# A change to a kernel

A Trainium2 kernel in Tile. Each change is traced through the code before it is run; then its result is given, and at the end why.

## The inputs

From the reference program:

~~~python
kernel_name = 'mk_seq_preln_d1_jaxref_r8_61decb'
_drawn_inputs = setup_inputs
def setup_inputs(seed: int=0):
    np.random.seed(seed)
    _w = jnp.asarray
    def _L0_attn_setup():
        import jax, jax.numpy as jnp
        import numpy as np
        import math
        NH, NKV, D = (32, 8, 128)
        def _alibi_slopes(n):
            cp2 = 2 ** math.floor(math.log2(n))
            base = 2.0 ** (-8.0 / cp2)
            slopes = base ** np.arange(1, cp2 + 1, dtype=np.float32)
            if cp2 != n:
                extra_base = 2.0 ** (-4.0 / cp2)
                extra = extra_base ** np.arange(1, 1 + 2 * (n - cp2), 2, dtype=np.float32)
                slopes = np.concatenate([slopes, extra])
            return slopes.astype(np.float32)
        key = jax.random.key(seed)
        k1, k2, k3 = jax.random.split(key, 3)
        B, S, H = (4, 128, 512)
        qkv_out = NH * D + 2 * NKV * D
        return {'hidden_states': jax.random.normal(k1, (B, S, H), jnp.float32) * 0.02, 'w_qkv': jax.random.normal(k2, (H, qkv_out), jnp.float32) * 0.02, 'w_o': jax.random.normal(k3, (NH * D, H), jnp.float32) * 0.02}
    _L0_attn_in = _L0_attn_setup()
    def _L0_ffn_setup():
        import jax, jax.numpy as jnp
        import numpy as np
        IN_F = 512
        OUT_F = 512
        N_CLUSTERS = 64
        THRESHOLD = 0.01
        TEMPERATURE = 0.1
        BATCH, SEQ = (4, 256)
        key = jax.random.key(seed)
        k1, k2, k3, k4, k5 = jax.random.split(key, 5)
        s = 1.0 / np.sqrt(IN_F)
        return {'input': jax.random.normal(k1, (BATCH, SEQ, IN_F), dtype=jnp.float32), 'weight': jax.random.normal(k2, (OUT_F, IN_F), dtype=jnp.float32) * s, 'bias': jax.random.uniform(k3, (OUT_F,), dtype=jnp.float32, minval=-s, maxval=s), 'centroids': jax.random.normal(k4, (N_CLUSTERS, IN_F), dtype=jnp.float32) * s, 'assignments': jax.random.randint(k5, (OUT_F,), 0, N_CLUSTERS, dtype=jnp.int32)}
    _L0_ffn_in = _L0_ffn_setup()
    _d = {'L0_attn_hidden_states': _L0_attn_in['hidden_states'], 'L0_attn_w_qkv': _L0_attn_in['w_qkv'], 'L0_attn_w_o': _L0_attn_in['w_o'], 'L0_ffn_weight': _L0_ffn_in['weight'], 'L0_ffn_bias': _L0_ffn_in['bias'], 'L0_ffn_centroids': _L0_ffn_in['centroids'], 'L0_ffn_assignments': _L0_ffn_in['assignments']}
    _x0 = _d['L0_attn_hidden_states']
    _d['L0_attn_hidden_states'] = jax.random.normal(jax.random.fold_in(jax.random.key(seed), 1), (8, 256, 512), dtype=_x0.dtype)
    del _x0
    return _d
def setup_inputs(seed=0):
    import zlib
    import numpy as np
    out = dict(_drawn_inputs(seed))
    spreads = {}
    factors = {'L0_ffn_bias': 3.354}
    for name, (base, spread) in spreads.items():
        noise = np.random.default_rng([zlib.crc32(name.encode()), seed]).standard_normal(out[name].shape)
        drawn = base * np.exp(spread * noise) if base else spread * noise
        out[name] = jnp.asarray(drawn.astype(out[name].dtype))
    for name, factor in factors.items():
        out[name] = (out[name] * factor).astype(out[name].dtype)
    return out
~~~

## The kernel

This version passes the check below.

~~~python
import math
from contextlib import ExitStack
import numpy as np
import concourse.bass as bass
import concourse.bacc as bacc
import concourse.tile as tile
from concourse import mybir
from concourse.bass import ts
from concourse.bass_utils import run_bass_kernel_spmd
from concourse.masks import make_identity
from concourse._compat import with_exitstack
F32 = mybir.dt.float32
I32 = mybir.dt.int32
AF = mybir.ActivationFunctionType
ALU = mybir.AluOpType
AX = mybir.AxisListType
PSUM = bass.MemoryType.PSUM
B, S, H = 8, 256, 512
NH, NKV, D = 32, 8, 128
G = NH // NKV
NCL = 64
P = 128
NC_H = H // P
PT_TOK = 2 * S
NPAIR = B // 2
TPP = PT_TOK // P
NT = B * S // P
EPS = 1e-5
THRESHOLD = 0.01
TEMPERATURE = 0.1
MASKED = 3.0e38
X2_BUFS = 8
def alibi_slopes(n):
    base = 2.0 ** (-8.0 / n)
    return [float(s) for s in base ** np.arange(1, n + 1, dtype=np.float32)]
def sqrt_distances():
    k = np.arange(P)[:, None]
    q = np.arange(S)[None, :]
    d = np.where(q >= k, np.sqrt(np.maximum(q - k, 0).astype(np.float32)), np.float32(MASKED))
    return np.ascontiguousarray(d.astype(np.float32))
@with_exitstack
def block_kernel(
    ctx: ExitStack,
    tc: tile.TileContext,
    x: bass.AP,
    w_qkv: bass.AP,
    w_o: bass.AP,
    w_ffn_t: bass.AP,
    ffn_bias: bass.AP,
    centroids_t: bass.AP,
    assignments: bass.AP,
    dist: bass.AP,
    out: bass.AP,
):
    nc = tc.nc
    xf = x.flatten_outer_dims()
    of = out.flatten_outer_dims()
    slopes = alibi_slopes(NH)
    ctx.enter_context(tc.manual_schedule())
    const = ctx.enter_context(tc.tile_pool(name="const", bufs=1))
    wpool = ctx.enter_context(tc.tile_pool(name="w", bufs=1))
    work = ctx.enter_context(tc.tile_pool(name="work", bufs=1))
    small = ctx.enter_context(tc.tile_pool(name="small", bufs=4))
    dram = ctx.enter_context(tc.tile_pool(name="dram", bufs=4, space=bass.MemoryType.DRAM))
    p_acc = ctx.enter_context(tc.tile_pool(name="p_acc", bufs=3, space=PSUM))
    p_long = ctx.enter_context(tc.tile_pool(name="p_long", bufs=1, space=PSUM))
    p_sc = ctx.enter_context(tc.tile_pool(name="p_sc", bufs=2, space=PSUM))
    p_tp = ctx.enter_context(tc.tile_pool(name="p_tp", bufs=1, space=PSUM))
    x2_hbm = [dram.tile([PT_TOK, H], F32, tag=f"x2_hbm{p}", name=f"x2_hbm{p}", bufs=1) for p in range(NPAIR - 2)]
    y_hbm = [dram.tile([PT_TOK, H], F32, tag=f"y_hbm{p}", name=f"y_hbm{p}", bufs=1) for p in range(NPAIR - 2)]
    alibi_hbm = [dram.tile([P, G * S], F32, tag=f"al_hbm{kv}", name=f"al_hbm{kv}", bufs=1) for kv in range(NKV)]
    sub = ALU.subtract
    gp, ve = nc.gpsimd.tensor_tensor, nc.vector.tensor_tensor
    def a_side(raw, s1, s2, s4):
        return dict(A11=raw[0], A12=raw[1], A21=raw[2], A22=raw[3], S1=s1, S2=s2, S3=raw[2], S4=s4)
    def b_side(raw, t1, t2, t4):
        return dict(B11=raw[0], B12=raw[1], B21=raw[2], B22=raw[3], T1=t1, T2=t2, T3=raw[1], T4=t4)
    def a_sums(tt, a, which="S1 S2 S3 S4"):
        for s in which.split():
            if callable(a[s]):
                a[s] = a[s]()
            if s == "S1":
                tt(a["S1"], a["A21"], a["A22"], ALU.add)
            elif s == "S2":
                tt(a["S2"], a["S1"], a["A11"], sub)
            elif s == "S3":
                tt(a["S3"], a["A11"], a["A21"], sub)
            else:
                tt(a["S4"], a["A12"], a["S2"], sub)
    def b_sums(tt, b, which="T1 T2 T3 T4"):
        for s in which.split():
            if callable(b[s]):
                b[s] = b[s]()
            if s == "T1":
                tt(b["T1"], b["B12"], b["B11"], sub)
            elif s == "T2":
                tt(b["T2"], b["B22"], b["T1"], sub)
            elif s == "T3":
                tt(b["T3"], b["B22"], b["B12"], sub)
            else:
                tt(b["T4"], b["B21"], b["T2"], sub)
    FACTORS = {1: ("A11", "B11"), 2: ("A12", "B21"), 3: ("S4", "B22"), 4: ("A22", "T4"),
               5: ("S1", "T1"), 6: ("S2", "T2"), 7: ("S3", "T3")}
    def strassen(name, tag, a, b, pairs, c, n):
        ps = {}
        def product(i, bank, first):
            mms = pairs(a[FACTORS[i][0]], b[FACTORS[i][1]])
            for j, (cols, lhsT, rhs) in enumerate(mms):
                nc.tensor.matmul(bank[:, cols], lhsT=lhsT, rhs=rhs, start=first and j == 0,
                                 stop=j == len(mms) - 1, skip_group_check=True)
        def like(bank, x):
            return bank[:, :n] if len(x.shape) == 2 else bank[:, :n].rearrange("p (e t) -> p e t", e=x.shape[1])
        def step(i):
            if i in (1, 5):
                pool, t = (p_long, tag) if i == 1 else (p_acc, "acc")
                ps[i] = pool.tile([P, 512], F32, tag=t, name=f"ps_{name}{'ac'[i == 5]}")
            if i in (1, 6, 7, 4):
                product(i, ps[1], i == 1)
                x = c[{1: 0, 6: 1, 7: 3, 4: 2}[i]]
                nc.scalar.copy(x, like(ps[1], x))
            elif i == 2:
                bank = p_acc.tile([P, 512], F32, tag="acc", name=f"ps_{name}b")
                product(2, bank, True)
                nc.vector.tensor_add(c[0], c[0], like(bank, c[0]))
            elif i == 5:
                product(5, ps[5], True)
                nc.vector.tensor_add(c[3], c[3], like(ps[5], c[3]))
            else:
                product(3, ps[5], False)
                nc.vector.tensor_add(c[1], c[1], like(ps[5], c[1]))
        return step
    x2 = {}
    def load_x2(t):
        x2[t] = work.tile([P, H], F32, tag="x2", name=f"x2_{t}", bufs=X2_BUFS)
        nc.sync.dma_start(x2[t], xf[ts(t, P), :])
    xn_sb = {}
    wv, wk, wq, wo = {}, {}, {}, {}
    HH = H // 2
    def load_wv(p, half, behind=None):
        w = wpool.tile([P, NC_H, 512], F32, tag="wv", name="wv")
        if behind is not None:
            nc.gpsimd.tensor_copy(w[:, 0, :1], behind[:, 0, :1])
        nc.sync.dma_start(
            w, w_qkv[:, (NH + NKV) * D + half * 512 : (NH + NKV) * D + (half + 1) * 512]
            .rearrange("(c p) n -> p c n", p=P))
        wv[p, half] = [w[:, 2 * k : 2 * k + 2, ts(m, HH)] for m in range(2) for k in range(2)]
    def load_w_ffn():
        w = wpool.tile([P, NC_H, H], F32, tag="wv", name="w_ffn")
        nc.sync.dma_start(w, w_ffn_t.rearrange("(c p) n -> p c n", p=P))
        return w
    def load_wk(p, j):
        w = wpool.tile([P, NC_H, 2 * D], F32, tag="wk", name="wk")
        nc.sync.dma_start(
            w, w_qkv[:, (NH + 2 * j) * D : (NH + 2 * j + 2) * D].rearrange("(c p) n -> p c n", p=P))
        wk[p, j] = [w[:, 2 * k : 2 * k + 2, ts(m, D)] for m in range(2) for k in range(2)]
    def sum_weights(tt, blocks, at, n, which="S1 S2 S3 S4"):
        s = wpool.tile([P, 3, 2, n], F32, tag="e_t", name="e_t")
        blocks[at] = a_side(blocks[at], *(s[:, j] for j in range(3)))
        a_sums(tt, blocks[at], which)
    def load_wq(g):
        kv = g % NKV
        w = wpool.tile([P, NC_H, G * D], F32, tag="wq", name="wq", bufs=2)
        nc.sync.dma_start(
            w, w_qkv[:, kv * G * D : (kv + 1) * G * D].rearrange("(c p) n -> p c n", p=P))
        v = w.rearrange("p (k c) (e m d) -> p k c e m d", k=2, e=2, m=2)
        s = [lambda n=n, b=b: wpool.tile([P, 2, 2, D], F32, tag=f"wq_{n}", name=f"wq_{n}", bufs=b)
             for n, b in (("s1", 2), ("s2", 1), ("s4", 1))]
        wq[g] = a_side([v[:, k, :, :, m, :] for m in range(2) for k in range(2)], *s)
    def load_wo(g):
        kv = g % NKV
        w = wpool.tile([P, 2, 2, 2, HH], F32, tag="wo", name="wo", bufs=2)
        nc.sync.dma_start(
            w.rearrange("p e k n c -> p (e k) (n c)"),
            w_o[kv * G * D : (kv + 1) * G * D, :].rearrange("(h p) n -> p h n", p=P))
        t = [lambda n=n, b=b: wpool.tile([P, 2, HH], F32, tag=f"wo_{n}", name=f"wo_{n}", bufs=b)
             for n, b in (("t1", 2), ("t2", 1), ("t4", 1))]
        wo[g] = b_side([w[:, :, k, n, :] for k in range(2) for n in range(2)], *t)
    for i in range(TPP):
        load_x2(i)
    load_wk(0, 0)
    load_wq(0)
    eps = const.tile([P, 1], F32, name="eps")
    nc.gpsimd.memset(eps, EPS)
    ones = const.tile([P, P], F32, name="ones")
    nc.gpsimd.memset(ones, 1.0)
    ident = const.tile([P, P], F32, name="ident")
    make_identity(nc, ident)
    dist_sb = const.tile([P, S], F32, name="dist_sb")
    nc.gpsimd.dma_start(dist_sb, dist)
    hits_any = const.tile([P, NCL], F32, name="hits_any")
    nc.vector.memset(hits_any, 0.0)
    cent = const.tile([P, NC_H, NCL], F32, name="cent")
    bias_bc = const.tile([P, H], F32, name="bias_bc")
    def norm_stats(*tiles):
        n = len(tiles)
        mv = small.tile([P, 2, 2], F32, tag="mv", name="mv", bufs=2)[:, :n]
        for j, t in enumerate(tiles):
            stats = small.tile([P, 6], F32, tag="stats", name=f"stats_{t}")
            nc.vector.bn_stats(stats, x2[t])
            nc.vector.bn_aggr(mv[:, j], stats)
        return mv, tiles
    def norm_root(found):
        mv, tiles = found
        rstd = small.tile([P, 2], F32, tag="rstd", name="rstd", bufs=2)[:, : len(tiles)]
        nc.scalar.activation(rstd, mv[:, :, 1], AF.Sqrt, bias=eps)
        return mv, tiles, rstd
    def norm_scale(found):
        mv, tiles, rstd = found
        nc.vector.reciprocal(rstd, rstd)
        shift = small.tile([P, 2], F32, tag="shift", name="shift", bufs=2)[:, : len(tiles)]
        nc.vector.scalar_tensor_tensor(shift, mv[:, :, 0], -1.0, rstd, ALU.mult, ALU.mult)
        return tiles, rstd, shift
    def norm_write(found, tags=("xn", "xn")):
        tiles, rstd, shift = found
        for j, t in enumerate(tiles):
            xn = xn_sb[t] = work.tile([P, H], F32, tag=tags[j], name=f"xn_{t}", bufs=2)
            nc.scalar.activation(xn, x2[t], AF.Identity, bias=shift[:, j : j + 1], scale=rstd[:, j : j + 1])
    def normalise(found, tags=("xn", "xn")):
        norm_write(norm_scale(norm_root(found)), tags)
    def transpose_into(dst, xn, t, tp=None, copy=nc.scalar.copy):
        if tp is None:
            tp = p_tp.tile([P, 512], F32, tag="tp", name=f"tpx_{t}")
        for c in range(NC_H):
            nc.tensor.transpose(tp[:, ts(c, P)], xn[:, ts(c, P)], ident)
        copy(dst, tp.rearrange("p (c q) -> p c q", c=NC_H))
    xT = {}
    xB = {}
    def norm_tile(p, i, **kw):
        if i == 0:
            xT[p] = work.tile([P, NC_H, PT_TOK], F32, tag="xT", name="xT", bufs=2)
        t = p * TPP + i
        transpose_into(xT[p][:, :, ts(i, P)], xn_sb[t], t, **kw)
    def sum_x(p, which):
        if p in xB:
            b_sums(ve, xB[p], which)
            return
        s = work.tile([P, 3, 2, S], F32, tag="xT_t", name="xT_t")
        xB[p] = b_side([xT[p][:, 2 * k : 2 * k + 2, ts(n, S)] for k in range(2) for n in range(2)],
                       *(s[:, j] for j in range(3)))
        b_sums(ve, xB[p], which)
    kT_sb, qT_sb, v_sb = {}, {}, {}
    def project_v(p, half, i):
        if i == 0:
            v_sb[p, half] = work.tile([P, TPP, 512], F32, tag="v", name="v", bufs=2)
        v = v_sb[p, half]
        return strassen("v", "aw", wv[p, half], xB[p],
                        lambda w, x: [(slice(0, HH), x[:, c, ts(i, P)], w[:, c, :]) for c in range(2)],
                        [v[:, n * 2 + i, ts(m, HH)] for m in range(2) for n in range(2)], HH)
    def project_k(p, j):
        kT = kT_sb[p, j] = work.tile([P, 2, PT_TOK], F32, tag="kT", name="kT", bufs=2)
        return strassen("k", "aw", wk[p, j], xB[p],
                        lambda w, x: [(slice(0, S), w[:, c, :], x[:, c, :]) for c in range(2)],
                        [kT[:, m, ts(n, S)] for m in range(2) for n in range(2)], S)
    def project_q(g):
        qT = qT_sb[g] = work.tile([P, G, PT_TOK], F32, tag="qT", name="qT", bufs=2)
        v = qT.rearrange("p (e m) t -> p e m t", m=2)
        return strassen("q", "aq", wq[g], xB[g // NKV],
                        lambda w, x: [(ts(e, S), w[:, c, e, :], x[:, c, :]) for e in range(2) for c in range(2)],
                        [v[:, :, m, ts(n, S)] for m in range(2) for n in range(2)], 512)
    bias_sb = {}
    def alibi_bias(g):
        p, kv = divmod(g, NKV)
        t = bias_sb[g] = work.tile([P, G, S], F32, tag="alibi", name="alibi", bufs=2)
        if p == 0:
            for h in range(G):
                nc.gpsimd.tensor_scalar(t[:, h, :], dist_sb, -slopes[kv * G + h], None, ALU.mult)
            nc.sync.dma_start(alibi_hbm[kv], t.rearrange("p h q -> p (h q)"))
        else:
            nc.sync.dma_start(t.rearrange("p h q -> p (h q)"), alibi_hbm[kv])
    K0, K1 = G * S, G * P
    J0, J1 = K0 // 32, K1 // 32
    s_sb, inv_sb, bc_sb = {}, {}, {}
    def scores(u, i):
        g, bb = divmod(u, 2)
        qT, kT = qT_sb[g], kT_sb[g // NKV, g % NKV // 2][:, g % 2, :]
        t0 = bb * S
        bias = bias_sb[g]
        if i == 0:
            s_sb[u] = work.tile([P, K0 + K1], F32, tag="s", name="s", bufs=3)
        s = s_sb[u]
        sc = p_sc.tile([P, 512], F32, tag="sc", name="sc")
        if i < 2:
            hh = 2 * i
            nc.tensor.matmul(sc, lhsT=kT[:, t0 : t0 + P], rhs=qT[:, hh : hh + 2, t0 : t0 + S],
                             start=True, stop=True)
            nc.vector.scalar_tensor_tensor(
                s[:, hh * S : (hh + 2) * S], sc, D ** -0.5,
                bias[:, hh : hh + 2, :].rearrange("p h q -> p (h q)"), ALU.mult, ALU.add)
        else:
            nc.tensor.matmul(sc, lhsT=kT[:, t0 + P : t0 + S], rhs=qT[:, :, t0 + P : t0 + S],
                             start=True, stop=True)
            nc.vector.scalar_tensor_tensor(
                s[:, K0:].rearrange("p (h q) -> p h q", h=G), sc.rearrange("p (h q) -> p h q", h=G),
                D ** -0.5, bias[:, :, :P], ALU.mult, ALU.add)
    def over_keys(s, r, which, op):
        a, b = which * J0, 2 * J0 + which * J1
        first, second = r[:, a : a + J0], r[:, b : b + J1]
        nc.vector.tensor_reduce(first, s[:, :K0].rearrange("p (j q) -> p j q", q=32), AX.X, op, apply_transpose=True)
        nc.vector.tensor_reduce(second, s[:, K0:].rearrange("p (j q) -> p j q", q=32), AX.X, op, apply_transpose=True)
        late = first.rearrange("p (h i) -> p h i", h=G)[:, :, 4:8]
        nc.vector.tensor_tensor(late, late, second.rearrange("p (h i) -> p h i", h=G), op)
    def over_quadrants(u, r, has_max, has_sum):
        lo, hi = (0 if has_max else J0), (2 * J0 if has_sum else J0)
        tp = p_tp.tile([P, 512], F32, tag="tp", name="tp_r")
        nc.tensor.transpose(tp[:hi, :P], r[:, :hi], ident)
        row = small.tile([2 * J0, 32], F32, tag="row", name="row", bufs=2)
        for on, a, op in ((has_max, 0, ALU.max), (has_sum, J0, ALU.add)):
            if on:
                nc.vector.tensor_reduce(row[a : a + J0], tp[a : a + J0, :P].rearrange("j (c q) -> j q c", q=32),
                                        AX.X, op)
        if has_sum:
            nc.vector.reciprocal(row[J0:], row[J0:])
        hbm = dram.tile([2 * J0, 32], F32, tag="row_hbm", name="row_hbm")
        nc.sync.dma_start(hbm[lo:hi], row[lo:hi])
        for on, i in ((has_max, 0), (has_sum, 1)):
            if on:
                if i == 0 or u == 0:
                    bc_sb[u] = work.tile([P, 2, G, S], F32, tag="bc", name="bc")
                to = bc_sb[min(u, NU - 1)][:, i if u < NU else 0]
                if i == 1:
                    inv_sb[u - 1] = to
                nc.sync.dma_start(to.rearrange("p h q -> p (h q)"),
                                  hbm[ts(i, J0)].rearrange("j q -> (j q)").partition_broadcast(P))
    def subtract_max(u, i):
        s, mx = s_sb[u], bc_sb[u][:, 0]
        if i == 0:
            k0 = s[:, :K0].rearrange("p (h q) -> p h q", h=G)
            gp(k0, k0, mx, sub)
        else:
            k1 = s[:, K0:].rearrange("p (h q) -> p h q", h=G)
            ve(k1, k1, mx[:, :, P:], sub)
    o_sb = {}
    def attend(u, e):
        g, bb = divmod(u, 2)
        p, kv = divmod(g, NKV)
        v = v_sb[p, kv // 4]
        vc = ts(kv % 4, D)
        i0 = bb * 2
        pT, inv = s_sb[u], inv_sb[u]
        if e == 0:
            oT = work.tile([P, 2, 2, 2, P], F32, tag="oT", name="oT")
            o_s = work.tile([P, 3, 2, P], F32, tag="o_s", name="o_s")
            o_sb[u] = oT, a_side([oT[:, :, k, m, :] for m in range(2) for k in range(2)],
                                 *(o_s[:, j] for j in range(3)))
        oT = o_sb[u][0]
        hh = 2 * e
        av = p_acc.tile([P, 512], F32, tag="acc", name="av")
        av3 = av.rearrange("p (h q) -> p h q", h=2)
        nc.tensor.matmul(av, lhsT=v[:, i0, vc], rhs=pT[:, hh * S : (hh + 2) * S], start=True, stop=False)
        nc.tensor.matmul(av3[:, :, P:S], lhsT=v[:, i0 + 1, vc],
                         rhs=pT[:, K0 + hh * P : K0 + (hh + 2) * P].rearrange("p (h q) -> p h q", h=2),
                         start=False, stop=True)
        ve(oT[:, e].rearrange("p k m q -> p k (m q)"), av3, inv[:, hh : hh + 2, :], ALU.mult)
    late_adds = []
    def project_out(u):
        direct = u == NU - 1
        g, bb = divmod(u, 2)
        a, b = o_sb[u][1], wo[g]
        t = g // NKV * TPP + bb * 2
        c11, c12, c21, c22 = (x2[t + m][:, ts(n, HH)] for m in range(2) for n in range(2))
        snap = None if direct else work.tile([P, 3, HH], F32, tag="snap", name="snap")
        ps = {}
        def product(i, bank, first):
            x, y = a[FACTORS[i][0]], b[FACTORS[i][1]]
            for e in range(2):
                nc.tensor.matmul(bank[:, :HH], lhsT=x[:, e, :], rhs=y[:, e, :], start=first and e == 0,
                                 stop=e == 1, skip_group_check=True)
        def step(i):
            if i in (1, 6, 7, 4):
                if i == 1:
                    ps[1] = p_long.tile([P, 512], F32, tag="aw", name="ps_oa")
                product(i, ps[1], i == 1)
                if i == 4:
                    nc.vector.tensor_add(c21, c21, ps[1][:, :HH])
                else:
                    j, c = {1: (0, c11), 6: (1, c12), 7: (2, c22)}[i]
                    if direct:
                        nc.vector.tensor_add(c, c, ps[1][:, :HH])
                        return
                    nc.scalar.copy(snap[:, j], ps[1][:, :HH])
                    late_adds.append((c, snap[:, j]))
            elif i == 2:
                bank = p_acc.tile([P, 512], F32, tag="acc", name="ps_ob")
                product(2, bank, True)
                nc.vector.tensor_add(c11, c11, bank[:, :HH])
            else:
                if i == 5:
                    ps[5] = p_acc.tile([P, 512], F32, tag="acc", name="ps_oc")
                product(i, ps[5], i == 5)
                c = c22 if i == 5 else c12
                nc.vector.tensor_add(c, c, ps[5][:, :HH])
        return step
    def flush_adds():
        for c, s in late_adds:
            gp(c, c, s, ALU.add)
        late_adds.clear()
    y_sb, xnT_sb, stores = {}, {}, []
    def ffn_transpose(t, tag="xnT", **kw):
        xnT_sb[t] = work.tile([P, NC_H, P], F32, tag=tag, name=f"xnT_{tag}")
        transpose_into(xnT_sb[t], xn_sb[t], t, **kw)
    ffn_sb = {}
    SPLIT = (1, 2, 3)
    def ffn_logits_product(t):
        xnT = xnT_sb[t]
        lg = p_sc.tile([P, 512], F32, tag="sc", name="lg")
        for c in range(NC_H):
            nc.tensor.matmul(lg[:, :NCL], lhsT=xnT[:, c, :], rhs=cent[:, c, :],
                             start=c == 0, stop=c == NC_H - 1)
        ffn_sb[t] = lg
    def ffn_max(t):
        lg = ffn_sb[t]
        nmax = small.tile([P, 1], F32, tag="cmax", name="cmax")
        nc.vector.tensor_reduce(nmax, lg[:, :NCL], AX.X, ALU.max, negate=True)
        nc.vector.tensor_scalar(nmax, nmax, 1.0 / TEMPERATURE, None, ALU.mult)
        ffn_sb[t] = lg, nmax
    def ffn_logits(t):
        ffn_logits_product(t)
        ffn_max(t)
    def ffn_exp(t):
        lg, nmax = ffn_sb[t]
        e = small.tile([P, NCL], F32, tag="e", name="e", bufs=3)
        esum = small.tile([P, 1], F32, tag="esum", name="esum")
        nc.scalar.activation(e, lg[:, :NCL], AF.Exp, bias=nmax, scale=1.0 / TEMPERATURE, accum_out=esum)
        ffn_sb[t] = e, esum
    def ffn_dense(t, w_ffn):
        xnT = xnT_sb[t]
        ps = p_acc.tile([P, 512], F32, tag="acc", name="ps_f")
        for c in range(NC_H):
            nc.tensor.matmul(ps, lhsT=xnT[:, c, :], rhs=w_ffn[:, c, :],
                             start=c == 0, stop=c == NC_H - 1)
        y_sb[t] = ps
    def ffn_bias_add(t, y=None):
        if y is None:
            y = work.tile([P, H], F32, tag="y", name="y", bufs=2)
        nc.vector.tensor_add(y, y_sb[t], bias_bc)
        y_sb[t] = y
    def ffn_hits(t):
        e, esum = ffn_sb[t]
        nc.vector.reciprocal(esum, esum)
        nc.vector.tensor_scalar(e, e, esum, THRESHOLD, ALU.mult, ALU.is_gt)
        nc.vector.tensor_tensor(hits_any, hits_any, e, ALU.max)
    def ffn_qsel(t):
        qsel = small.tile([P, 1], F32, tag="qsel", name="qsel")
        nc.vector.tensor_reduce(qsel, ffn_sb[t][0], AX.X, ALU.max)
        ffn_sb[t] = qsel
    def ffn_end(t):
        p, i = divmod(t, TPP)
        y, qsel = y_sb[t], ffn_sb[t]
        if t in SPLIT:
            nc.vector.tensor_scalar(y, y, qsel, None, ALU.mult)
        else:
            nc.vector.scalar_tensor_tensor(y, y, qsel, x2[t], ALU.mult, ALU.add)
        if p < NPAIR - 2:
            stores.append((y_hbm[p][ts(i, P), :], y))
            stores.append((x2_hbm[p][ts(i, P), :], x2[t]))
    NG = NPAIR * NKV
    NU = 2 * NG
    SPP = 2 * NKV
    onehot = const.tile([NCL, H], F32, name="onehot")
    def load_assignments():
        asg = work.tile([NCL, H], I32, tag="y", name="asg", bufs=2)
        nc.sync.dma_start(asg, assignments.partition_broadcast(NCL))
        return asg
    def onehot_of_columns(asg):
        wrap = work.tile([NCL, H], F32, tag="y", name="wrap", bufs=2)
        nc.vector.tensor_copy(onehot, asg)
        nc.vector.tensor_scalar(wrap, onehot, 0.0, float(NCL), ALU.is_lt, ALU.mult)
        nc.vector.tensor_add(onehot, onehot, wrap)
        nc.vector.tensor_scalar(onehot, onehot, 0.0, float(NCL - 1), ALU.max, ALU.min)
        cid_i = const.tile([NCL, 1], I32, name="cid_i")
        nc.gpsimd.iota(cid_i, pattern=[[0, 1]], base=0, channel_multiplier=1)
        cid = const.tile([NCL, 1], F32, name="cid")
        nc.vector.tensor_copy(cid, cid_i)
        nc.vector.tensor_scalar(onehot, onehot, cid, None, ALU.is_equal)
    warm = small.tile([P, 1], F32, tag="qsel", name="warm")
    nc.scalar.activation(warm, eps, AF.Sqrt)
    tp1 = p_sc.tile([P, 512], F32, tag="sc", name="tpx_1")
    tp2 = p_sc.tile([P, 512], F32, tag="sc", name="tpx_2")
    for i in range(14):
        nc.tensor.matmul(tp1[:, :P], lhsT=ones, rhs=ones, start=True, stop=True)
    found01 = norm_stats(0, 1)
    normalise(found01)
    found23 = norm_stats(2, 3)
    norm_tile(0, 0)
    sum_x(0, "")
    found23 = norm_root(found23)
    norm_tile(0, 1, tp=tp1, copy=nc.vector.tensor_copy)
    norm_write(norm_scale(found23), tags=("y", "y"))
    alibi_bias(0)
    sum_weights(gp, wk, (0, 0), D, "S1")
    load_wv(0, 0, wk[0, 0]["S1"])
    a_sums(gp, wk[0, 0], "S2 S3 S4")
    a_sums(gp, wq[0], "S1 S2")
    load_wq(1)
    load_wo(0)
    nc.sync.dma_start(cent, centroids_t.rearrange("(c p) n -> p c n", p=P))
    nc.sync.dma_start(bias_bc, ffn_bias.partition_broadcast(P))
    k, q = project_k(0, 0), project_q(0)
    k(1)
    norm_tile(0, 2, tp=tp2, copy=nc.vector.tensor_copy)
    norm_tile(0, 3)
    k(2)
    sum_x(0, "T1 T2 T3 T4")
    a_sums(gp, wq[0], "S3 S4")
    q(1), q(2), k(6), k(7), k(5), k(4), k(3)
    sum_weights(ve, wv, (0, 0), HH)
    q(6), q(7), q(5), q(4), q(3)
    a_sums(gp, wq[1], "S1 S2 S3")
    w_ffn = None
    y_late = None
    back = []
    last = NT - TPP
    first_late = last - TPP
    found = None
    for u in range(NU + 2):
        g, bb = divmod(u, 2)
        p, kv = divmod(g, NKV)
        slot = u % SPP
        own, old, out_ = u < NU, 0 < u <= NU, u >= 2
        more_q, more_p = own and g + 1 < NG, own and p + 1 < NPAIR
        r = small.tile([P, 2 * (J0 + J1)], F32, tag="r", name="r", bufs=2) if own or old else None
        nothing = lambda i: None
        if own:
            scores(u, 0)
            scores(u, 1)
        flush_adds()
        if bb == 0 and g >= 1:
            b_sums(gp, wo[g - 1], "T2 T4")
        if 0 < u < NU:
            subtract_max(u - 1, 0)
        e, qq = nothing, nothing
        if own and slot in (0, 1, 8, 9):
            e = project_v(p, slot // 8, bb)
        elif own and slot in (3, 7, 11):
            e = project_k(p, (slot + 1) // 4)
        elif more_p and slot == 15:
            e = project_k(p + 1, 0)
        if more_q:
            if bb == 0:
                q = project_q(g + 1)
            qq = q
        ww = {}
        def w(*steps):
            for i in steps:
                if out_:
                    if i == 1:
                        ww[0] = project_out(u - 2)
                    ww[0](i)
        t_ffn = None
        if own and 3 <= slot < 7 and 0 < p < NPAIR - 1:
            t_ffn = (p - 1) * TPP + slot - 3
        if u >= NU - 2:
            t_ffn = first_late + u - (NU - 2)
        def f(part):
            if t_ffn is not None:
                if part == 0:
                    ffn_transpose(t_ffn)
                elif part == 1:
                    ffn_logits(t_ffn)
                    ffn_exp(t_ffn)
                    ffn_dense(t_ffn, w_ffn)
                elif part == 2:
                    ffn_bias_add(t_ffn, y_late[:, t_ffn % TPP, :] if t_ffn >= first_late else None)
                else:
                    ffn_hits(t_ffn)
                    ffn_qsel(t_ffn)
                    ffn_end(t_ffn)
        t_norm = None
        if more_p and slot in (10, 11):
            t_norm = (p + 1) * TPP + 2 * (slot - 10)
        elif own and p > 0 and slot in (2, 4) and p < NPAIR - 1:
            t_norm = (p - 1) * TPP + slot - 2
        elif u in (NU - 3, NU - 1):
            t_norm = (NPAIR - 2) * TPP + u - (NU - 3)
        def norm(part):
            nonlocal found
            if t_norm is not None:
                found = (lambda _: norm_stats(t_norm, t_norm + 1), norm_root, norm_scale, norm_write)[part](found)
        def max_and_old():
            scores(u, 2)
            over_keys(s_sb[u], r, 0, ALU.max)
            if old:
                subtract_max(u - 1, 1)
            if u > 0 and slot in (0, 8):
                a_sums(ve, wv[p, slot // 8], "S3 S4")
        def more_sums():
            if more_p and slot == 14:
                sum_x(p + 1, "T3 T4")
        def exp_old():
            if old:
                nc.scalar.activation(s_sb[u - 1], s_sb[u - 1], AF.Exp)
        def sum_old():
            if old:
                over_keys(s_sb[u - 1], r, 1, ALU.add)
        alone = u == 0 or NU - 2 <= u < NU
        def rows_max():
            if alone:
                over_quadrants(u, r, True, False)
        def rows():
            if old:
                over_quadrants(u, r, own and not alone, True)
        def behind_rows():
            f(3)
            norm(2)
            if own and (slot == 7 or slot == 15 and more_p):
                sum_weights(ve, wv, (p, 1) if slot == 7 else (p + 1, 0), HH, "S1 S2")
            if more_p and slot == 13:
                sum_x(p + 1, "T1 T2")
        def av(i):
            if out_:
                attend(u - 2, i)
                if i == 1:
                    a_sums(gp, o_sb[u - 2][1])
        def x(i):
            if more_p and slot in (11, 12):
                norm_tile(p + 1, 2 * (slot - 11) + i)
        if bb == 0 and own:
            qq(1), e(1), max_and_old(), e(2), f(0), av(0), e(6), exp_old(), av(1), more_sums(), rows_max(), f(1), e(7), qq(2)
            if u == 4:
                onehot_of_columns(asg)
            f(2), norm(0), e(5), e(4), qq(6), e(3), x(0), w(1), x(1), sum_old(), w(5, 6), norm(1), qq(7), w(2)
            rows(), behind_rows(), w(7, 3), norm(3), w(4)
        elif u < NU - 1:
            e(1), qq(4), e(2), max_and_old(), f(0), e(6), av(0), exp_old(), e(7), av(1), f(1), e(5), qq(5)
            f(2), norm(0), e(4), e(3), x(0), w(1), x(1), sum_old(), w(5, 6), norm(1), qq(3), w(2)
            rows(), behind_rows(), w(7, 3), norm(3), w(4)
        elif own:
            max_and_old(), f(0), av(0), exp_old(), av(1), rows_max(), f(1)
            f(2), norm(0), w(1), sum_old(), w(5, 6), norm(1), w(2)
            rows(), subtract_max(u, 0), subtract_max(u, 1)
            f(3), norm(2), w(7)
            nc.scalar.activation(s_sb[u], s_sb[u], AF.Exp)
            w(3), norm(3), w(4)
        elif bb == 0:
            sum_old(), av(0), av(1), f(0), rows(), f(1), w(1, 5), f(2), w(6, 2, 7, 3, 4), f(3)
        else:
            av(0), f(0), av(1), f(1)
            normalise(norm_stats(last, last + 1), tags=("y", "y"))
            w(1), f(2), w(2, 5, 6)
            ffn_transpose(last)
            w(3)
            found = norm_root(norm_stats(last + 2))
            ffn_transpose(last + 1, "snap")
            w(7)
            norm_write(norm_scale(found))
            ffn_logits_product(last), ffn_logits_product(last + 1)
            w(4)
        for dst, src in stores:
            nc.sync.dma_start(dst, src)
        stores.clear()
        if bb == 0:
            if own and g + 2 < NG:
                load_wq(g + 2)
            if more_q:
                alibi_bias(g + 1)
                a_sums(gp, wq[g + 1], "S4")
            if slot in (2, 6, 10) and own or more_p and slot == 14:
                sum_weights(gp, wk, (p + (slot == 14), (slot + 2) // 4 % 4), D)
        else:
            if own and g + 2 < NG:
                a_sums(gp, wq[g + 2], "S1 S2 S3")
            if own:
                b_sums(gp, wo[g], "T1 T3")
            if more_q:
                load_wo(g + 1)
        if own and slot in (0, 4, 8):
            load_wk(p, slot // 4 + 1)
        if more_p and slot == 12:
            load_wk(p + 1, 0)
        if own and slot == 1 and 0 < p < NPAIR - 1 or u == NU - 6:
            w_ffn = load_w_ffn()
        if own and slot == (6 if 0 < p < NPAIR - 1 else 4):
            load_wv(p, 1)
        if more_p and slot == 10:
            load_wv(p + 1, 0)
        if more_p and slot == 8:
            for i in range(TPP):
                load_x2((p + 1) * TPP + i)
        if u == 2:
            asg = load_assignments()
        if u == NU - 3:
            y_late = work.tile([P, TPP, H], F32, tag="v", name="y_late", bufs=2)
        if u == NU - 1:
            for i, (tag, pool) in enumerate((("xT", work), ("wq", wpool))):
                both = []
                for hbm in (x2_hbm[i], y_hbm[i]):
                    t = pool.tile([P, TPP, H], F32, tag=tag, name=f"back_{tag}", bufs=2)
                    nc.sync.dma_start(t, hbm.rearrange("(i p) h -> p i h", p=P))
                    both.append(t)
                back.append(both)
            y_last = [work.tile([P, 2, H], F32, tag=tag, name=f"y_{tag}", bufs=2) for tag in ("kT", "alibi")]
    y_of = lambda i: y_last[i // 2][:, i % 2, :]
    ffn_dense(last, w_ffn)
    normalise(norm_stats(last + 3))
    ffn_max(last), ffn_exp(last)
    ffn_max(last + 1), ffn_exp(last + 1)
    ffn_transpose(last + 2, copy=nc.vector.tensor_copy)
    ffn_transpose(last + 3, "o_s", tp=p_acc.tile([P, 512], F32, tag="acc", name="tpx_late"), copy=nc.vector.tensor_copy)
    ffn_logits_product(last + 2), ffn_logits_product(last + 3)
    t_ffn = last - 1
    f(3)
    ffn_hits(last), ffn_qsel(last), ffn_hits(last + 1)
    ffn_max(last + 2), ffn_exp(last + 2)
    ffn_max(last + 3), ffn_exp(last + 3)
    ffn_dense(last + 1, w_ffn)
    ffn_hits(last + 2), ffn_hits(last + 3)
    cnt = p_tp.tile([P, 512], F32, tag="tp", name="cnt")
    nc.tensor.matmul(cnt[:NCL, :P], lhsT=hits_any, rhs=ones, start=True, stop=True)
    csel = work.tile([NCL, P], F32, tag="oT", name="csel")
    nc.vector.tensor_scalar(csel, cnt[:NCL, :P], 0.0, None, ALU.is_gt)
    rsel = p_tp.tile([P, 512], F32, tag="tp", name="rsel")
    nc.tensor.matmul(rsel, lhsT=csel, rhs=onehot, start=True, stop=True)
    for i in (2, 3, 1):
        ffn_qsel(last + i)
    for i in (2, 3):
        nc.scalar.activation(y_of(i), bias_bc, AF.Copy, scale=ffn_sb[last + i])
        gp(y_of(i), y_of(i), x2[last + i], ALU.add)
    ffn_bias_add(last, y_of(0)), ffn_end(last)
    ffn_dense(last + 2, w_ffn)
    rsel_sb = work.tile([P, H], F32, tag="s", name="rsel_sb", bufs=3)
    nc.scalar.copy(rsel_sb, rsel)
    ffn_dense(last + 3, w_ffn)
    ffn_bias_add(last + 1, y_of(1)), ffn_end(last + 1)
    for t in SPLIT:
        xt, yt = back[0][0][:, t, :], back[0][1][:, t, :]
        gp(yt, yt, rsel_sb, ALU.mult)
        gp(xt, xt, yt, ALU.add)
        nc.gpsimd.dma_start(of[ts(t, P), :], xt)
    n = 0
    for t in range(NT):
        if t in SPLIT:
            continue
        p, i = divmod(t, TPP)
        if t >= last + 2:
            nc.vector.scalar_tensor_tensor(y_of(i), y_sb[t], ffn_sb[t], y_of(i), ALU.mult, ALU.add)
        if p < NPAIR - 2:
            xt, yt = back[p][0][:, i, :], back[p][1][:, i, :]
        else:
            xt, yt = x2[t], y_of(i) if t >= last else y_sb[t]
        nc.vector.copy_predicated(xt, rsel.bitcast(I32), yt)
        (nc.sync if n % 2 == 0 else nc.scalar).dma_start(of[ts(t, P), :], xt)
        n += 1
def kernel(**inputs):
    arrays = {
        "x": np.ascontiguousarray(inputs["L0_attn_hidden_states"]),
        "w_qkv": np.ascontiguousarray(inputs["L0_attn_w_qkv"]),
        "w_o": np.ascontiguousarray(inputs["L0_attn_w_o"]),
        "w_ffn_t": np.ascontiguousarray(np.asarray(inputs["L0_ffn_weight"]).T),
        "ffn_bias": np.ascontiguousarray(inputs["L0_ffn_bias"]),
        "centroids_t": np.ascontiguousarray(np.asarray(inputs["L0_ffn_centroids"]).T),
        "assignments": np.ascontiguousarray(inputs["L0_ffn_assignments"]),
        "dist": sqrt_distances(),
    }
    nc = bacc.Bacc("TRN2", target_bir_lowering=False, num_devices=1)
    args = [
        nc.dram_tensor(f"in_{name}", a.shape, mybir.dt.from_np(a.dtype), kind="ExternalInput").ap()
        for name, a in arrays.items()
    ]
    args.append(nc.dram_tensor("out_0", (B, S, H), F32, kind="ExternalOutput").ap())
    with tile.TileContext(nc) as tc:
        block_kernel(tc, *args)
    r = run_bass_kernel_spmd(nc, [{f"in_{name}": a for name, a in arrays.items()}], core_ids=[0])
    return r.results[0]["out_0"]
~~~

## The check

Each version is built for the chip and then run in the instruction-level simulator with its race detector on. The run must end, and the outputs must be finite and agree with the reference within bounds. A version can fail by a data race, a semaphore race, a deadlock, NaN or inf, wrong values, a read of memory that it has not written, or a refusal by the build. The simulator fills memory that was never written with NaN and refuses most reads of bytes that still belong to an earlier tile. Tile gives a tile its slot at its first write; tiles of one tag take their slots in the order in which the code first writes them, while other ready work may be reordered; a deadlock over slots is found when the kernel is built.

## Change 1, to the kernel above

~~~diff
--- before.py
+++ after.py
@@ -416,19 +416,21 @@
     def ffn_logits(t):
         ffn_logits_product(t)
         ffn_max(t)
-    def ffn_exp(t):
+    def ffn_exp(t, e=None):
         lg, nmax = ffn_sb[t]
-        e = small.tile([P, NCL], F32, tag="e", name="e", bufs=3)
+        if e is None:
+            e = small.tile([P, NCL], F32, tag="e", name="e", bufs=3)
         esum = small.tile([P, 1], F32, tag="esum", name="esum")
         nc.scalar.activation(e, lg[:, :NCL], AF.Exp, bias=nmax, scale=1.0 / TEMPERATURE, accum_out=esum)
         ffn_sb[t] = e, esum
-    def ffn_dense(t, w_ffn):
+    def ffn_dense(t, w_ffn, chunks=range(NC_H)):
         xnT = xnT_sb[t]
-        ps = p_acc.tile([P, 512], F32, tag="acc", name="ps_f")
-        for c in range(NC_H):
+        if 0 in chunks:
+            y_sb[t] = p_acc.tile([P, 512], F32, tag="acc", name="ps_f")
+        ps = y_sb[t]
+        for c in chunks:
             nc.tensor.matmul(ps, lhsT=xnT[:, c, :], rhs=w_ffn[:, c, :],
                              start=c == 0, stop=c == NC_H - 1)
-        y_sb[t] = ps
     def ffn_bias_add(t, y=None):
         if y is None:
             y = work.tile([P, H], F32, tag="y", name="y", bufs=2)
@@ -636,6 +638,7 @@
         else:
             av(0), f(0), av(1), f(1)
             normalise(norm_stats(last, last + 1), tags=("y", "y"))
+            ffn_hits(t_ffn), ffn_qsel(t_ffn)
             w(1), f(2), w(2, 5, 6)
             ffn_transpose(last)
             w(3)
@@ -697,25 +700,24 @@
     ffn_transpose(last + 2, copy=nc.vector.tensor_copy)
     ffn_transpose(last + 3, "o_s", tp=p_acc.tile([P, 512], F32, tag="acc", name="tpx_late"), copy=nc.vector.tensor_copy)
     ffn_logits_product(last + 2), ffn_logits_product(last + 3)
-    t_ffn = last - 1
-    f(3)
-    ffn_hits(last), ffn_qsel(last), ffn_hits(last + 1)
     ffn_max(last + 2), ffn_exp(last + 2)
-    ffn_max(last + 3), ffn_exp(last + 3)
-    ffn_dense(last + 1, w_ffn)
-    ffn_hits(last + 2), ffn_hits(last + 3)
+    ffn_max(last + 3), ffn_exp(last + 3, work.tile([P, NCL], F32, tag="kT", name="e_last", bufs=2))
+    ffn_dense(last + 1, w_ffn, (0, 1))
+    for i in range(4):
+        ffn_hits(last + i)
     cnt = p_tp.tile([P, 512], F32, tag="tp", name="cnt")
     nc.tensor.matmul(cnt[:NCL, :P], lhsT=hits_any, rhs=ones, start=True, stop=True)
     csel = work.tile([NCL, P], F32, tag="oT", name="csel")
     nc.vector.tensor_scalar(csel, cnt[:NCL, :P], 0.0, None, ALU.is_gt)
     rsel = p_tp.tile([P, 512], F32, tag="tp", name="rsel")
     nc.tensor.matmul(rsel, lhsT=csel, rhs=onehot, start=True, stop=True)
-    for i in (2, 3, 1):
+    ffn_dense(last + 1, w_ffn, (2, 3))
+    for i in (2, 3, 0, 1):
         ffn_qsel(last + i)
     for i in (2, 3):
         nc.scalar.activation(y_of(i), bias_bc, AF.Copy, scale=ffn_sb[last + i])
         gp(y_of(i), y_of(i), x2[last + i], ALU.add)
-    ffn_bias_add(last, y_of(0)), ffn_end(last)
+    ffn_end(last - 1), ffn_bias_add(last, y_of(0)), ffn_end(last)
     ffn_dense(last + 2, w_ffn)
     rsel_sb = work.tile([P, H], F32, tag="s", name="rsel_sb", bufs=3)
     nc.scalar.copy(rsel_sb, rsel)
~~~

### Trace

1. The hunks, in order.
 - `ffn_exp(t, e=None)`: the tile for the exponentials may be passed in; otherwise tag "e", bufs=3.
 - `ffn_dense(t, w_ffn, chunks)`: the product can be issued in parts; the bank (tag "acc") is taken when chunk 0 is in the part and kept in `y_sb[t]`.
 - Branch u = NU+1: adds `ffn_hits(t_ffn), ffn_qsel(t_ffn)` after the `normalise` of last and last+1.
 - Tail: removes `f(3)` for last-1 and the early hits and qsel of last. Moves all hits of last..last+3 together, gives last+3 a "kT" tile, and splits the dense of last+1 around `cnt` and `rsel`. Takes qsel in the order 2, 3, 0, 1, and places `ffn_end(last - 1)` after these.

2. Which tile does the new line in u = NU+1 name? NU = 64, NT = 16, last = 12, first_late = 8. At u = 65, t_ffn = 8 + 65 - 62 = 11 = last-1. `f(1)` in the same branch has already run `ffn_exp(11)`, so `ffn_sb[11]` holds `(e, esum)`. `ffn_hits(11)` writes e as a mask, and `ffn_qsel(11)` reduces it and replaces the entry by a qsel tile. Names and writers are in order here.

3. Does tag "e" have room? After `ffn_qsel(11)`, e(11) has no later reader. Tiles 12, 13 and 14 then take the three slots, and 15 takes `e_last`. e(10) went in `f(3)` at u = 64. Three live on bufs=3 closes this tag.

4. Can `e_last` share "kT" with `y_last[0]`? bufs=2, old tiles kT(3,2) and kT(3,3), whose last readers are the scores of pair 3, all before u = 64. `e_last` is first written by the `ffn_exp(15)` activation, `y_last[0]` later by `ffn_bias_add(12, y_of(0))`. One slot each. The activation writes SBUF from a PSUM source, which ScalarE may do, and fills all 64 columns before `ffn_hits(15)` reads them.

5. Do "esum" and "cmax" fit, with bufs=4 from the pool? esum 12, 13, 14, 15 are live together until the hits loop; esum(11) was released by `ffn_hits(11)`. Four on four. Each cmax is read last by its own `ffn_exp`, so at most two are live at a time.

6. Is the split dense of tile 13 still one accumulation? Chunks (0, 1): start at c = 0, stop false. Chunks (2, 3): stop at c = 3. Between them come `cnt` and `rsel`, in the "tp" bank. The Trainium skill's PSUM page says a first matmul clears the written bits over its own 2 KiB bank and quadrants only, so the half-finished sum in an "acc" bank keeps its bits. Bank count for "acc", bufs=3: ps_f(12), tpx_late (read by the copy before), ps_f(13). ps_f(14) takes the slot of tpx_late; ps_f(15) comes after `ffn_bias_add(12)`. Sound.

7. "tp", bufs=1: tpx of tile 14 is copied out, then `cnt`, read by `csel`, then `rsel`, as each first write is preceded in the code by the last read of the previous holder. `hits_any` now gets tile 11 in u = 65 and tiles 12..15 in the loop, all before the `cnt` matmul; max does not care about order.

8. Now tag "qsel": `small.tile([P, 1], F32, tag="qsel", name="qsel")` names no bufs, so it takes 4 from `small`. Which are live in the tail? Earlier ones: warm has no reader; qsel(10) is read by `ffn_end(10)` inside `f(3)` at u = 64. So the count starts at zero live.
 - u = 65: qsel(11), live 1. Its only reader is `ffn_end(last - 1)`, the operation `scalar_tensor_tensor(y, y, qsel, x2[t], ...)`.
 - Loop `for i in (2, 3, 0, 1)`: qsel(14), live 2; qsel(15), live 3; qsel(12), live 4; qsel(13) needs a fifth.

9. Could one of the four be released before qsel(13) is written? qsel(14) and qsel(15) are read by the Copy activations below the loop and again by `scalar_tensor_tensor(y_of(i), y_sb[t], ffn_sb[t], ...)` in the final loop. qsel(12) is read by `ffn_end(last)`. qsel(11) is read by `ffn_end(last - 1)`. All four readers stand below the qsel loop in the code. Before the change the same tag held 12, 14, 15, 13, since `f(3)` read qsel(11) at once: exactly four. The change stretches the life of qsel(11) and makes five.

10. Does engine order break the tie? `ffn_qsel` is `nc.vector.tensor_reduce`, and both `ffn_end` forms involved are `nc.vector.scalar_tensor_tensor`. The Trainium skill's PSUM page says the VectorE queue is strict FIFO. The write of qsel(13) waits for the release of a slot. The earliest release is behind `ffn_end(11)`, which sits later on the same queue. In code order that is a cycle.

11. Might the scheduler issue `ffn_end(11)` first? Its operands, y_late, qsel(11) and x2[11], are ready and do not depend on qsel(13), so a scheduler free to pass a blocked instruction could escape. However, the kernel enters `tc.manual_schedule()`, which points to the written order being kept. How strictly it does so is not printed; this is the one remaining doubt. Every other tag checked in the tail has its release above the next claim in the code.

12. The remaining arithmetic holds: `ffn_end(11)` still reads `y_late` filled by `f(2)`, and `y_sb[11]` is copied out in the final loop, after it. No value, bounds or race fault turned up. Forecast: the build meets the fifth qsel tile with four slots held by readers that come later on the same in-order engine, and reports a deadlock over slots.

Verdict before the run: it deadlocks (chance of passing: 10 in 100).

### Result

The version deadlocked.

~~~text
DeadlockException: Deadlock detected!
Tile qsel_8626 (needed by I-8627, InstTensorReduce from kernel.py::446) is waiting for a slot of tag 'qsel' (without tag= or offset=, a tile's tag is its name) of pool 'small' (bufs=4); all of that tag's slots are held by qsel_8471, qsel_8620, qsel_8622, qsel_8624.
Tile ps_f_8642 (needed by I-8643, InstMatmult from kernel.py::432) is waiting for a slot of tag 'acc' of pool 'p_acc' (bufs=3); all of that tag's slots are held by ps_f_8533, ps_f_8597, ps_f_8635.
If the tiles on a line above must be live at the same time, raise bufs= for their tag or give some of them another tag.
  line 762, in kernel: with tile.TileContext(nc) as tc:
~~~

## Trying a fix

Steps 8 to 10 found this: `qsel_8626` is tile 13's, while `qsel_8471`, `qsel_8620`, `qsel_8622` and `qsel_8624` are those of 11, 14, 15 and 12. `ps_f_8642`, tile 15's, waits behind them. Releasing 11 before claiming 13 needs no fifth buffer.

~~~diff
--- before.py
+++ after.py
@@ -713,10 +713,11 @@
     nc.tensor.matmul(rsel, lhsT=csel, rhs=onehot, start=True, stop=True)
     ffn_dense(last + 1, w_ffn, (2, 3))
-    for i in (2, 3, 0, 1):
+    for i in (2, 3, 0):
         ffn_qsel(last + i)
     for i in (2, 3):
         nc.scalar.activation(y_of(i), bias_bc, AF.Copy, scale=ffn_sb[last + i])
         gp(y_of(i), y_of(i), x2[last + i], ALU.add)
-    ffn_end(last - 1), ffn_bias_add(last, y_of(0)), ffn_end(last)
+    ffn_end(last - 1), ffn_qsel(last + 1)
+    ffn_bias_add(last, y_of(0)), ffn_end(last)
     ffn_dense(last + 2, w_ffn)
     rsel_sb = work.tile([P, H], F32, tag="s", name="rsel_sb", bufs=3)
~~~

Tiles 11, 14, 15 and 12 fill the four slots, and `ffn_end(last - 1)` frees one before tile 13 claims it. `ffn_bias_add(last, ...)` can then release the bank for `ps_f` of tile 15. Tile 13's exponentials live longer, but no later tile claims tag "e", and `ffn_end(last + 1)` still follows its qsel. No space is added. A hidden fault in the split product or `e_last` is the remaining, small risk. Chance of passing: 91 in 100.

The patched version passed the check.

The run confirms that the patched version builds and agrees with the reference in the simulator; it was not run on a chip. The patch cures the fault for the check. Tile 13's claim now finds three tiles live, those of 14, 15 and 12, since tile 11's is released, and takes the fourth slot. It gives up only having `ffn_qsel(last + 1)` ahead of `ffn_end(last - 1)` on VectorE; the split product, `e_last` and the delayed `ffn_end(last - 1)` stay.

## Why change 1 failed

The deciding rule is slot counting against `bufs=4`: a tile claims its slot at its first write, and when all slots of its tag are held, that claim can never be met if every release waits for it, here because the first release stands behind it on the same in-order queue. The slot rule comes from the description of the check, the written order on the VectorE queue from `tc.manual_schedule()`, which the kernel enters. Before the change `f(3)` wrote and read tile 11's qsel before the other four were taken. The chip question does not arise, since the build stops first.

On a chip. The build stops while the instructions are being ordered, so no program exists and nothing reaches a chip.

The trace in hindsight. The forecast of a deadlock was right, and steps 8 to 10 decided it. Step 11 left open whether the scheduler might issue `ffn_end(11)` past the blocked reduce; the result settles that it did not. Step 6 noted that the last dense product follows `ffn_bias_add(12)` but did not say that it would stall too; the second line of the message shows it. The patched version passed, so the fault in 'qsel' hid no second one that this check finds.

To carry over. When a change moves a tile's reader below other allocations of the same tag, recount the live tiles at each allocation against `bufs`. Where the count exceeds `bufs`, check whether some release can come without the blocked write; it cannot if each one stands behind that write on the same engine while `tc.manual_schedule()` keeps the written order, or depends on it through other engines.
